# A change to a kernel

A Trainium2 kernel in raw Bass. Each change is traced through the code before it is run; then its result is given, and at the end why.

## The inputs

From the reference program:

~~~python
kernel_name = 'mk_vit_tower_d1_tok_img768_r4_592249'
~~~

The reference program's inputs, by name, type and shape:

~~~text
x: float32 [8, 3, 64, 64]
L0_tok_W0: float32 [64, 48]
L0_tok_b0: float32 [64]
L0_tok_W1: float32 [64, 192]
L0_tok_b1: float32 [64]
L0_tok_W2: float32 [64, 768]
L0_tok_b2: float32 [64]
L0_tok_Wf: float32 [192, 192]
L0_tok_bf: float32 [192]
L0_tok_idx0: int32 [4096]
L0_tok_idx1: int32 [1024]
L0_tok_idx2: int32 [256]
L0_attn_W_qkv: float32 [192, 576]
L0_attn_W_out: float32 [192, 192]
L0_attn_b_out: float32 [192]
L0_ffn_norm_scale: float32 [192]
L0_ffn_gate_w: float32 [16, 192]
L0_ffn_gate_b: float32 [16]
L0_ffn_mlp1_w: float32 [16, 768, 192]
L0_ffn_mlp1_b: float32 [16, 768]
L0_ffn_mlp2_w: float32 [16, 192, 384]
L0_ffn_mlp2_b: float32 [16, 192]
~~~

## The kernel

This version passes the check below. Parts that the changes do not touch are left out, as marked.

~~~python
import numpy as np
import concourse.bass as bass
from concourse import mybir
from contextlib import ExitStack
F32 = mybir.dt.float32
F16 = mybir.dt.float16
I32 = mybir.dt.int32
U32 = mybir.dt.uint32
ALU = mybir.AluOpType
ACT = mybir.ActivationFunctionType
AX = mybir.AxisListType
P = 128
NB, NTOK, D = 8, 256, 192
NT = NB * NTOK // P
ROWS = NB * NTOK
D1 = D - P
EMB, GP, CH = 64, 16, 3
HD = 16
NH, NH0 = D // HD, P // HD
HW = HD + 1
ND0 = NH0 * HW
NDW = NH * HW
QW = 2 * P
NE, TOPK, HID = 16, 4, 384
QT = ROWS // P
# ... lines 26 to 37 stand in the diff
SQ = 2.0 ** 9
LN_EPS, RMS_EPS, ATT_EPS = 1e-5, 1e-5, 1e-6
LIMIT, ALPHA = 7.0, 1.702
# ... lines 41 to 70 stand in the diff
        WA = sb("WA", [P, 2 * (QW + 2 * D) + 2 * D])
# ... lines 72 to 74 left out
        GW = sb("GW", [P, 2, NE])
# ... lines 76 to 82 stand in the diff
        mark = [0]
        def carve(shape, dt=F32, parts=P):
            n = 1
            for k in shape:
                n *= k
            words = n if dt != F16 else n // 2
            a = mark[0]
            mark[0] += words
            assert mark[0] <= RW, mark[0]
            v = R[0:parts, a:a + words]
            if dt != F32:
                v = v.bitcast(dt)
            if len(shape) == 1:
                return v
            names = "abcde"[:len(shape)]
            return v.rearrange("p (" + " ".join(names) + ") -> p " + " ".join(names),
                               **{names[k]: shape[k] for k in range(len(shape))})
# ... lines 100 to 134 left out
            return G1w, raw_c15, raw_d15
# ... lines 136 to 142 stand in the diff
        tail = mark[0]
        hnT = carve([2, 3, 256], F16)
        ek, rk, phk = carve([2, D]), carve([2, D]), carve([2, 2, D])
        vx = carve([2, 2, NDW])
# ... lines 147 to 179 stand in the diff
        bank = [pairs[(k + 1) // 2 % 4][:, (k + 1) % 2, :] for k in range(8)]
# ... lines 181 to 187 left out
        s_aw = sem("s_attention_weights_loaded")
        s_raw = [sem(f"s_expert_loaded{e}") for e in range(NE)]
        s_dup = sem("s_high_tails_doubled")
# ... lines 191 to 193 left out
        s_ms = sem("s_constants_set")
        s_h = sem("s_h_matmul"); s_he = sem("s_h_copied")
        s_dv = sem("s_vector_chain")
        s_hn = sem("s_hn"); s_hh = sem("s_hn_high"); s_hr = sem("s_hn_rows"); s_hnt = sem("s_hn_transposed"); s_hnte = sem("s_hnT_copied")
        s_kv = sem("s_kv"); s_q = sem("s_q"); s_ke = sem("s_k_parts"); s_qe = sem("s_q_parts")
        s_phk = sem("s_phi_k"); s_phq = sem("s_phi_q")
# ... lines 200 to 216 stand in the diff
        s_fin = sem("s_final")
        block = ctx.enter_context(nc.Block())
        def wait(eng, s, v):
# ... lines 220 to 225 stand in the diff
            sp.dma_start(C32[:, :], c32).then_inc(s_c, 16)
            sp.dma_start(C16[:, :], c16).then_inc(s_c, 16)
            sp.dma_start(srow_raw[:, :], sraw).then_inc(s_c, 16)
# ... lines 229 to 238 left out
            sp.dma_start(GB[:, :], gb).then_inc(s_aw, 16)
            sp.dma_start(WO[:, 0, :], wo[0:P, :]).then_inc(s_aw, 16)
            sp.dma_start(WO[0:D1 + 1, 1, :], wo[P:D + 1, :]).then_inc(s_aw, 16)
            load_expert(NE - 3)
            load_expert(NE - 2)
# ... lines 244 to 292 stand in the diff
            po.wait_ge(s_z, 1)
            po.memset(CT1[D1:D1 + 1, :], 1.0).then_inc(s_ms, 1)
            po.wait_ge(s_ms, 1)
            po.wait_ge(s_idx, 16)
            def take(dst, src, col, s):
                po.indirect_dma_start(out=dst, out_offset=None, in_=src,
                                      in_offset=bass.IndirectOffsetOnAxis(ap=idx_sb[:, col:col + 1], axis=0)).then_inc(s, 16)
# ... lines 300 to 303 left out
            for k in range(2):
# ... lines 305 to 360 stand in the diff
            po.wait_ge(s_fin, 16)
        chain = {}
        def link(eng, ins):
            chain["n"] = chain.get("n", 0) + 1
            ins.then_inc(s_dv, 1)
            eng.wait_ge(s_dv, chain["n"])
        @block.vector
        def _(ve):
# ... lines 369 to 430 left out
            ve.scalar_tensor_tensor(out=GS16[0:D1, 3, :], in0=GS[0:D1, 1, :], scalar=SQ, in1=GS16[0:D1, 2, :],
                                    op0=ALU.mult, op1=ALU.subtract).then_inc(s_al, 1)
# ... lines 433 to 435 left out
            copy_x0(1)
# ... lines 437 to 449 stand in the diff
                    ve.wait_ge(s_he, t // 2 + 1)
                    ins = ve.bn_stats(bst[:, t, :], h_all[:, t, :])
                link(ve, ins)
                for t in range(t0, t1):
# ... lines 454 to 460 stand in the diff
                for j in range(2):
# ... lines 462 to 500 left out
            def second_statistics(b):
# ... lines 502 to 507 left out
                ve.wait_ge(s_h2, b + 1)
# ... lines 509 to 514 stand in the diff
                wait(ve, s_th, b)
                for j in range(2):
                    ins = ve.tensor_scalar(tp[:, j, :], h_all[:, 2 * b + j, :], mv2[:, 2 * b + j, 0:1],
                                           rr[:, p, 1, j:j + 1], ALU.subtract, ALU.mult)
# ... lines 519 to 525 stand in the diff
                ve.wait_ge(s_ga, b + 1)
                ve.scalar_tensor_tensor(out=g_all[:, 2 * b:2 * b + 2, :],
                                        in0=bank[7][:, 384:416].rearrange("p (t e) -> p t e", t=2), scalar=1.0 / SQ,
                                        in1=GB[:, :].rearrange("p (t e) -> p t e", t=1).broadcast_to([P, 2, NE]),
                                        op0=ALU.mult, op1=ALU.add).then_inc(s_gc, 1)
            full = [P, 2, TOPK, NE]
            def choose(b):
# ... lines 533 to 543 left out
                link(ve, ve.tensor_tensor(oh[:, p], iota16.rearrange("p (a k e) -> p a k e", a=1, k=1).broadcast_to(full),
                                          ixf[:, :, :].rearrange("p t (k e) -> p t k e", e=1).broadcast_to(full), ALU.is_equal))
# ... lines 546 to 551 stand in the diff
                link(ve, ve.tensor_reduce(es[:, :], ew[:, p, :, :], AX.X, ALU.add))
                link(ve, ve.reciprocal(es[:, :], es[:, :]))
                link(ve, ve.scalar_tensor_tensor(out=ew[:, p, :, :], in0=ew[:, p, :, :], scalar=1.0 / (SA * S2),
                                                 in1=es[:, :].rearrange("p (t k) -> p t k", k=1).broadcast_to([P, 2, TOPK]),
# ... lines 556 to 602 stand in the diff
                if s + 2 < NB:
# ... lines 604 to 609 left out
                divide(s)
# ... lines 611 to 617 stand in the diff
                if s >= 2:
# ... lines 619 to 622 left out
                    choose(s - 2)
# ... lines 624 to 650 stand in the diff
            link(ve, ve.tensor_copy(cnt[:, 1, :], cnt_i))
            link(ve, ve.tensor_tensor_scan(cnt[:, 2, :], ones16[:, 0:NE], cnt[:, 1, :], 0.0, ALU.mult, ALU.add))
# ... lines 653 to 673 stand in the diff
# ... lines 674 to 697 left out
        def _(ac):
# ... lines 699 to 746 left out
            ac.activation(GS16[:, 2, :], GS[:, 1, :], ACT.Copy, scale=SQ).then_inc(s_ah, 1)
            high(13)
            high(14)
# ... lines 750 to 762 stand in the diff
                wait(ac, s_hnt, b - 1)
                ac.activation(hr[:, p, :, 0:D], hn, ACT.Copy).then_inc(s_hh, 1)
# ... lines 765 to 785 left out
            def copy_attT(b):
                ac.wait_ge(s_att_t, b + 1)
                wait(ac, s_o, b)
                ac.activation(attT[:, 0, :], bank[6][:, 0:256], ACT.Copy)
                ac.activation(attT[0:D1, 1, :], bank[6][0:D1, 256:512], ACT.Copy).then_inc(s_att, 1)
# ... lines 791 to 799 stand in the diff
                wait(ac, s_ga, b - 1)
                ac.activation(tpT[:, p, :, :].rearrange("p c n -> p (c n)"), tptb, ACT.Copy).then_inc(s_tpte, 1)
            def base(b):
# ... lines 803 to 806 left out
                ins.then_inc(s_base, 1)
# ... lines 808 to 824 stand in the diff
# ... lines 825 to 830 left out
# ... lines 831 to 852 stand in the diff
                ac.wait_ge(s_tr, t + 1)
                ac.activation(Ct[:, p, :, :], trs[p][:, 0:384].rearrange("p (c t) -> p c t", c=3), ACT.Copy)
                ac.activation(Cb[0:D1, p, :], trs[p][0:D1, 128:256], ACT.Copy).then_inc(s_tc, 1)
            def sigmoid(t):
                p = t % 2
                ac.wait_ge(s_l1, t + 1)
                ac.activation(sg[:, p, :], bank[1 + 2 * p][:, 0:HID], ACT.Sigmoid, scale=ALPHA / S1).then_inc(s_sg, 1)
            def high_half(t):
                p = t % 2
# ... lines 862 to 868 stand in the diff
                ac.activation(yv[:, t % 4, :], bank[5][:, 0:D], ACT.Copy,
                              scale=Gr32[:, t % RING, bass.ds(e + D, 1)]).then_inc(s_y, 1)
# ... lines 871 to 880 left out
        def _(pe):
# ... lines 882 to 915 left out
            for k in range(2):
                pe.wait_ge(s_by, 3 + k)
                for q in range(2):
# ... lines 919 to 925 left out
# ... lines 926 to 932 stand in the diff
                for j in range(2):
                    t = slice(P * (2 * b + j), P * (2 * b + j + 1))
                    o = bank[4 + b % 4][:, D * j:D * (j + 1)]
# ... lines 936 to 945 stand in the diff
                wait(pe, s_hnte, b)
# ... lines 947 to 951 left out
            def tp_transposes(b):
                p = b % 2
                pe.wait_ge(s_row, b + 1)
                wait(pe, s_gc, b)
# ... lines 956 to 962 stand in the diff
                pe.wait_ge(s_hnte, b + 1)
                wait(pe, s_ke, b)
# ... lines 965 to 985 left out
            def state(b):
# ... lines 987 to 993 stand in the diff
                    mm(a, phk[:, p, j, 0:P], vx[:, p, j, 0:ND0], start=False, stop=j == 1)
# ... lines 995 to 1039 left out
            def keep_busy(n):
                for _ in range(n):
                    mm(bank[1], ident16, W2s[:, 0, 0, 0:512], start=True, stop=True)
            def ranks(b):
# ... lines 1044 to 1051 left out
                mm(o[:, NE:2 * NE], ones16, Mx[:, 2 * b, :], start=False, stop=True).then_inc(s_rp, 1)
            def counts():
                pe.wait_ge(s_mr, NB)
                pe.wait_ge(s_ma, 2 * NB - 1)
                pe.wait_ge(s_ru, NB - 1)
# ... lines 1057 to 1073 stand in the diff
# ... lines 1074 to 1077 left out
                    tp_transposes(s - 2)
# ... lines 1079 to 1086 stand in the diff
                if s >= 2:
# ... lines 1088 to 1091 left out
            project(NB - 1)
# ... lines 1093 to 1120 stand in the diff
                pe.wait_ge(s_gr[t % RING], 16 * (t // RING + 1))
                wait(pe, s_tc, t - 1)
                for c in range(3):
# ... lines 1124 to 1130 stand in the diff
                e = experts[t]
                pe.wait_ge(s_tc, t + 1)
                wait(pe, s_u, t - 1)
# ... lines 1134 to 1172 left out
def kernel(x, L0_tok_W0, L0_tok_b0, L0_tok_W1, L0_tok_b1, L0_tok_W2, L0_tok_b2, L0_tok_Wf, L0_tok_bf,
# ... lines 1174 to 1185 left out
# ... lines 1186 to 1192 stand in the diff
# ... lines 1193 to 1208 left out
    sraw = _np.stack([ns[0:P], _np.concatenate([tail, one[0, D1:]]),
# ... lines 1210 to 1232 stand in the diff
    m1c = _np.concatenate([m1[:, P:D], b1[:, None], b1[:, None], pat, b2r, b2r], axis=1)
# ... lines 1234 to 1242 left out
    p1 = _np.tile(interpolation(64), (2, 1))
    m16 = interpolation(16)
# ... lines 1245 to 1254 stand in the diff
           for k, v in arrays.items()}
# ... lines 1256 to 1259 left out
~~~

## The check

Each version is built for the chip and then run in the instruction-level simulator with its race detector on. The run must end, and the outputs must be finite and agree with the reference within bounds. A version can fail by a data race, a semaphore race, a deadlock, NaN or inf, wrong values, a read of memory that it has not written, or a refusal by the build. The simulator fills memory that was never written with NaN and refuses most reads of bytes that still belong to an earlier tile. The race detector takes semaphore waits and drains, with what follows from them, as order. Queue order serves between TensorE's matmuls and transposes, except in the row-tile case below; on another engine it does not order a compute instruction's write after an earlier compute instruction's read, whatever the distance. It also counts as data races, when nothing orders them, two engines on one PSUM bank and 32-partition quadrant, reads included; two matmuls from different row tiles of one tiling mode into one bank and quadrant; and two Pool instructions in which different Q7 cores both read or both write the same 16 partitions, the cores being counted from each operand's start partition. A wait on an engine's compute instruction covers its earlier compute instructions. Most reads of SBUF or PSUM bytes last written under another tensor's name are refused, padding included.

## Change 1, to the kernel above

~~~diff
--- before.py
+++ after.py
@@ -26,12 +26,11 @@
 TILES = ROWS * TOPK // P + NE - 1
 STEPS = TILES
 RING = 8
-AHEAD = 6
-TAB = STEPS + 1
 ROWC = D1 + 5
-CAP = 2048
+CAP = ROWS + P
 HC = HID // P
-ROWT = D + D + 2 * NE
+ROWW = D + NE + 1
+BUFS = 4
 S1 = 2.0 ** 9
 S2 = 2.0 ** 9
 SA = 2.0 ** 9
@@ -41,30 +40,29 @@
 SIGMAX = float(1.0 / (1.0 + np.exp(-np.float64(LIMIT * ALPHA))))
 MAGIC = 1597463007.0
 def build(nc, x0, x1, x2, idx, w0t, w1t, w2t, wft, bcol, wqk, wo, gw, gb, m1a, m1c, m2, sraw,
-          c32, c16, p1, p2, out):
+          c32, c16, p1, p2, pads, out):
     with ExitStack() as ctx:
         def sb(name, shape, dt=F32):
             return ctx.enter_context(nc.sbuf_tensor(name, shape, dt))
         def sem(name):
             return ctx.enter_context(nc.semaphore(name))
-        t_dram = nc.dram_tensor("t_dram", [ROWS + P, ROWT // 2], F32, kind="Internal").ap()
+        xs = nc.dram_tensor("xs", [NE * CAP + P, ROWW], F32, kind="Internal").ap()
         acc_odd = nc.dram_tensor("acc_odd", [ROWS + P, D], F32, kind="Internal").ap()
         W1s = sb("W1s", [P, NE, 4, 2 * HID], F16)
         W2s = sb("W2s", [P, NE, 2, HC * D], F16)
-        C32 = sb("C32", [P, 128 + ND0 + 16 + 2 + NT + NE + 1])
-        C16 = sb("C16", [P, 128 * 3 + 256 + ND0 + 2 * NE + P], F16)
+        C32 = sb("C32", [P, 128 + ND0 + 16 + 2 + NE])
+        C16 = sb("C16", [P, 128 * 3 + ND0 + 2 * NE + P], F16)
         srow_raw = sb("srow_raw", [P, 4])
         srow = sb("srow", [P, 3])
         ident, bmask = C32[:, 0:128], C32[:, 128:128 + ND0]
         c0 = 128 + ND0
-        iota16, pcol, pcol_pad, idv = (C32[:, c0:c0 + NE], C32[:, c0 + 16:c0 + 17], C32[:, c0 + 17:c0 + 18],
-                                       C32[:, c0 + 18:c0 + 18 + NT])
-        emask, jcol = C32[:, c0 + 18 + NT:c0 + 18 + NT + NE], C32[:, c0 + 18 + NT + NE:c0 + 19 + NT + NE]
-        ident16, ustrict, ones16, iota256 = C16[:, 0:128], C16[:, 128:256], C16[:, 256:384], C16[:, 384:640]
-        den16 = C16[:, 640:640 + ND0]
-        base16 = C16[:, 640 + ND0:640 + ND0 + 2 * NE]
-        bcol16 = C16[0:ROWC, 640 + ND0 + 2 * NE:640 + ND0 + 2 * NE + P]
-        idx_sb = sb("idx_sb", [P, 42], I32)
+        iota16, pcol, offcol, capb = (C32[:, c0:c0 + NE], C32[:, c0 + 16:c0 + 17], C32[:, c0 + 17:c0 + 18],
+                                      C32[:, c0 + 18:c0 + 18 + NE])
+        ident16, ustrict, ones16 = C16[:, 0:128], C16[:, 128:256], C16[:, 256:384]
+        den16 = C16[:, 384:384 + ND0]
+        base16 = C16[:, 384 + ND0:384 + ND0 + 2 * NE]
+        bcol16 = C16[0:ROWC, 384 + ND0 + 2 * NE:384 + ND0 + 2 * NE + P]
+        idx_sb = sb("idx_sb", [P, 42 + NT], I32)
         WF0 = sb("WF0", [P, D])
         WF1 = sb("WF1", [D1 + 1, D])
         BC = sb("BC", [P, 2])
@@ -76,7 +74,7 @@
         GS = sb("GS", [P, 2, NE])
         GS16 = sb("GS16", [P, 4, NE], F16)
         GB = sb("GB", [P, NE])
-        lz = sb("lz", [P, 208])
+        lz = sb("lz", [P, D])
         h_all = sb("h_all", [P, NT, D])
         RW = 11136
         R = sb("R", [P, RW])
@@ -136,7 +134,7 @@
         mark[0] = 0
         bst, mv, mv2 = carve([NT, 6]), carve([NT, 2]), carve([NT, 2])
         rs1, ve1 = carve([NT]), carve([NT])
-        nw = carve([3, NT])
+        nw = carve([NT])
         vv, rr = carve([2, 2, 2]), carve([2, 2, 2])
         nw2 = carve([2, 3, 4])
         hn, hr = carve([2, D]), carve([2, 2, 2 * D], F16)
@@ -147,33 +145,29 @@
         eq, rq, phq = carve([2 * 256]), carve([2 * 256]), carve([2, 256])
         kvm = carve([NDW])
         assert mark[0] <= RW - 2 * ROWS
-        rows32 = carve([2, 2, D])
-        rows = rows32.rearrange("p s t n -> p (s t n)").bitcast(F16).rearrange("p (s t n) -> p s t n", s=2, t=2)
+        rowb = carve([BUFS, 2, ROWW])
+        rows = rowb.rearrange("p s t n -> p (s t n)").bitcast(F16).rearrange("p (s t n) -> p s t n", s=BUFS, t=2)
         att, zz = carve([2, D]), carve([2, 2 * NH])
         attT = carve([2, 256])
         tp = carve([2, D])
-        tpT = carve([2, 3, 256], F16)
         g_all = carve([NT, NE])
-        Boh = WA[:, 0:1024].bitcast(F16).rearrange("p (n c) -> p n c", n=8)
+        tpT = WA[:, 0:768].bitcast(F16).rearrange("p (s c n) -> p s c n", s=2, c=3)
         oh = WA[:, 1024:1280].rearrange("p (s t k e) -> p s t k e", s=2, t=2, k=TOPK)
-        Aoh = carve([8, P], F16)
         mx8, ix8 = carve([2, 8]), carve([2, 8], U32)
         ixf, ew, es = carve([2, TOPK]), carve([2, 2, TOPK]), carve([2])
-        ohw, combs = carve([2, TOPK, NE]), carve([2, 2, NE])
+        ohw = carve([2, TOPK, NE])
         Mx, Mall = carve([NT, NE], F16), carve([NB, NE], F16)
-        sl_i, sl, slf = carve([3, 8], I32), carve([2, 8], F16), carve([8])
-        Lsum = carve([2 * P])
+        sl_i = carve([BUFS, 8], I32)
         mark[0] = tail
-        cnt_i, cnt, tt_e = carve([NE], I32), carve([5, NE]), carve([4])
-        Sel, lpad, LiT = carve([2, TAB], F16), carve([TAB]), carve([2 * P], F16)
+        cnt_i, cnt, tt_e = carve([NE], I32), carve([6, NE]), carve([6])
         mark[0] = 4 * D
         Ct, Cb = carve([2, 3, P], F16), carve([2, P], F16, parts=67)
         sg, lin, uu, av = (carve([2, HID]) for _ in range(4))
         ah, al = carve([2, HID], F16), carve([2, HID], F16)
         yv = carve([4, D])
-        Li = sb("Li", [P, TAB], I32)
-        tab = sb("tab", [1, P], I32)
-        Grw = carve([RING * ROWT // 2])
+        tab = sb("tab", [1, 2, P], I32)
+        prow = sb("prow", [1, NE], I32)
+        Grw = carve([RING * ROWW])
         Gr = Grw.bitcast(F16).rearrange("p (s n) -> p s n", s=RING)
         Gr32 = Grw.rearrange("p (s n) -> p s n", s=RING)
         pairs = [ctx.enter_context(nc.psum_tensor(f"pair{k}", [P, 2, 512], F32)) for k in range(4)]
@@ -200,17 +194,17 @@
         s_stt = sem("s_state"); s_kvm = sem("s_state_masked"); s_nd = sem("s_num_den"); s_atr = sem("s_att_rows"); s_att_t = sem("s_att_transposed")
         s_att = sem("s_attT_copied"); s_o = sem("s_attention_out"); s_h2 = sem("s_h2")
         s_tp = sem("s_tp"); s_th = sem("s_high_rows"); s_tpt = sem("s_tp_transposed"); s_tpte = sem("s_tpT_copied")
-        s_ga = sem("s_gate"); s_row = sem("s_rows_ready"); s_rowd = [sem(f"s_rows_stored{k}") for k in range(2)]
+        s_ga = sem("s_gate"); s_row = sem("s_rows_ready")
         s_z = sem("s_zero_rows"); s_zd = sem("s_zeros_stored")
-        s_mv = sem("s_second_statistics"); s_rr = sem("s_second_roots"); s_po = sem("s_gpsimd_chain")
+        s_mv = sem("s_second_statistics"); s_rr = sem("s_second_roots")
         s_gs = sem("s_gate_weights_scaled"); s_gc = sem("s_gates_copied"); s_ah = sem("s_attention_weights_high"); s_al = sem("s_attention_weights_low")
-        s_nx = sem("s_top_negated"); s_ex = sem("s_top_exp"); s_cb = sem("s_comb_ready"); s_cbd = [sem(f"s_comb_stored{k}") for k in range(2)]
+        s_nx = sem("s_top_negated"); s_ex = sem("s_top_exp"); s_cb = sem("s_comb_ready")
         s_mr = sem("s_members"); s_ma = sem("s_members_summed"); s_rp = sem("s_rank"); s_ru = sem("s_rank_used"); s_sl = sem("s_slots")
-        s_oha = sem("s_onehot_tile"); s_ohs = sem("s_onehot_scaled"); s_ohb = sem("s_onehot_row"); s_ohu = sem("s_onehot_used")
-        s_sel = sem("s_selection"); s_la = sem("s_list_added"); s_li = sem("s_list_selected")
+        s_idr = sem("s_row_numbers"); s_sct = [sem(f"s_rows_scattered{k}") for k in range(BUFS)]
+        s_cn = sem("s_counts"); s_pr = sem("s_pad_starts"); s_pad = sem("s_pads_stored")
         s_base = sem("s_base"); s_based = sem("s_base_stored")
         s_tabt = sem("s_table_columns"); s_tabp = sem("s_table_row"); s_tab = sem("s_table_ready")
-        s_gr = [sem(f"s_tile_gathered{k}") for k in range(RING)]
+        s_gr = [sem(f"s_tile_loaded{k}") for k in range(RING)]
         s_tr = sem("s_tile_transposed"); s_tc = sem("s_tile_copied"); s_l1 = sem("s_hidden"); s_sg = sem("s_sigmoid")
         s_lin = sem("s_linear_clipped"); s_u = sem("s_gated"); s_a = sem("s_a"); s_at = sem("s_a_transposed"); s_ahi = sem("s_a_high"); s_alo = sem("s_a_low")
         s_l2 = sem("s_y"); s_y = sem("s_y_weighted"); s_sc = [sem(f"s_scattered{k}") for k in range(2)]
@@ -220,6 +214,11 @@
             if v > 0:
                 eng.wait_ge(s, v)
         NCONST = 3 * 16
+        def store_pads(eng, experts):
+            eng.wait_ge(s_pr, 1)
+            for e in experts:
+                a = eng.value_load(prow[0:1, e:e + 1], min_val=0, max_val=NE * CAP - P)
+                eng.dma_start(xs[bass.ds(a, P), :], pads).then_inc(s_pad, 16)
         @block.sync
         def _(sp):
             sp.dma_start(idx_sb[:, :], idx).then_inc(s_idx, 16)
@@ -244,49 +243,27 @@
             sp.wait_ge(s_by, 2)
             sp.wait_ge(s_x, 6)
             load_expert(NE - 1)
+            sp.wait_ge(s_lo, NE)
+            sp.dma_start(W1s[D1:P, :, 2, :], W1s[0:D1, :, 2, :]).then_inc(s_dup, 16)
             sp.wait_ge(s_z, 1)
             for t in range(NT + 1):
-                sp.dma_start(acc_odd[t * P:(t + 1) * P, :], lz[:, 0:D]).then_inc(s_zd, 16)
-            sp.dma_start(out[ROWS:ROWS + P, :], lz[:, 0:D]).then_inc(s_zd, 16)
-            sp.dma_start(t_dram[ROWS:ROWS + P, :], lz[:, 0:ROWT // 2]).then_inc(s_zd, 16)
-            sp.wait_ge(s_lo, NE)
-            sp.dma_start(W1s[D1:P, :, 2, :], W1s[0:D1, :, 2, :]).then_inc(s_dup, 16)
-            tv = t_dram[0:ROWS, :].rearrange("(t p) n -> p t n", p=P)
+                sp.dma_start(acc_odd[t * P:(t + 1) * P, :], lz[:, :]).then_inc(s_zd, 16)
+            sp.dma_start(out[ROWS:ROWS + P, :], lz[:, :]).then_inc(s_zd, 16)
+            sp.dma_start(xs[NE * CAP:NE * CAP + P, :], pads).then_inc(s_pad, 16)
             ov = out[0:ROWS, :].rearrange("(t p) n -> p t n", p=P)
-            for b in range(NB + 1):
-                if b < NB:
-                    sp.wait_ge(s_row, b + 1)
-                    sp.dma_start(tv[:, 2 * b:2 * b + 2, 0:D], rows32[:, b % 2, :, :]).then_inc(s_rowd[b % 2], 16)
-                    sp.wait_ge(s_base, b + 1)
-                    sp.dma_start(ov[:, 2 * b:2 * b + 2, :], h_all[:, 2 * b:2 * b + 2, :]).then_inc(s_based, 16)
-                if b >= 1:
-                    c = b - 1
-                    sp.wait_ge(s_cb, c + 1)
-                    sp.dma_start(tv[:, 2 * c:2 * c + 2, D:D + NE], combs[:, c % 2, :, :]).then_inc(s_cbd[c % 2], 16)
-        def roots(eng, b, then):
-            p = b % 2
-            var, mean = mv2[:, 2 * b:2 * b + 2, 1], mv2[:, 2 * b:2 * b + 2, 0]
-            f = "p a t -> p (a t)"
-            y, v = rr[:, p, :, :].rearrange(f), vv[:, p, :, :].rearrange(f)
-            s0, s1, s2 = nw2[:, p, 0, :], nw2[:, p, 1, :], nw2[:, p, 2, :]
-            then(eng.tensor_scalar(vv[:, p, 0, :], var, LN_EPS, None, ALU.add))
-            then(eng.tensor_scalar(s0[:, 0:2], vv[:, p, 0, :], RMS_EPS, None, ALU.mult))
-            then(eng.tensor_tensor(vv[:, p, 1, :], s0[:, 0:2], var, ALU.add))
-            then(eng.tensor_scalar(y.bitcast(I32), v.bitcast(I32), -0.5, MAGIC, ALU.mult, ALU.add))
-            for _ in range(3):
-                then(eng.tensor_tensor(s0, y, y, ALU.mult))
-                then(eng.tensor_tensor(s1, s0, v, ALU.mult))
-                then(eng.tensor_scalar(s2, s1, -0.5, 1.5, ALU.mult, ALU.add))
-                then(eng.tensor_tensor(y, y, s2, ALU.mult))
-            then(eng.tensor_tensor(s0[:, 0:2], mean, rr[:, p, 0, :], ALU.mult))
-            eng.tensor_scalar(s1[:, 0:2], s0[:, 0:2], -1.0, None, ALU.mult)
-            eng.tensor_scalar(s2[:, 0:2], rr[:, p, 0, :], 1.0, None, ALU.add).then_inc(s_rr, 1)
-        def onehot_row(eng, b):
-            eng.wait_ge(s_sl, b + 1)
-            wait(eng, s_ohu, b)
-            for n in range(8):
-                ins = eng.tensor_scalar(Boh[:, n, :], iota256, slf[:, n:n + 1], None, ALU.is_equal)
-            ins.then_inc(s_ohb, 1)
+            for b in range(NB):
+                sp.wait_ge(s_base, b + 1)
+                sp.dma_start(ov[:, 2 * b:2 * b + 2, :], h_all[:, 2 * b:2 * b + 2, :]).then_inc(s_based, 16)
+            store_pads(sp, range(0, NE // 2))
+            sp.wait_ge(s_tab, 1)
+            sp.wait_ge(s_pad, 16 * (NE + 1))
+            for k in range(BUFS):
+                sp.wait_ge(s_sct[k], 16 * 8 * NB // BUFS)
+            for t in range(STEPS):
+                off = sp.value_load(tab[0:1, 1, t:t + 1], min_val=0, max_val=NE * CAP)
+                if t >= RING:
+                    sp.wait_ge(s_sc[t % 2], 16 * ((t - RING) // 2 + 1))
+                sp.dma_start(Gr32[:, t % RING, :], xs[bass.ds(off, P), :]).then_inc(s_gr[t % RING], 16)
         @block.gpsimd
         def _(po):
             po.memset(lz[:, :], 0.0).then_inc(s_z, 1)
@@ -305,56 +282,37 @@
                 for j in range(16):
                     q = 16 * k + j
                     take(G0w[:, 24 * q:24 * (q + 1)], x0, q, s_g0[k])
-            po.wait_ge(s_he, NB)
+            po.wait_ge(s_h, 1)
+            po.wait_ge(s_lo, NE)
             po.memset(vx[:, :, :, :], 1.0).then_inc(s_ms, 1)
             po.wait_ge(s_ms, 2)
+            po.wait_ge(s_h, NB)
             po.memset(attT[D1:D1 + 1, 1, :], 1.0).then_inc(s_ms, 1)
             po.wait_ge(s_ms, 3)
             po.memset(Mall[:, 0, :], 0.0).then_inc(s_ma, 1)
-            def members(b):
-                po.wait_ge(s_mr, b + 1)
-                po.wait_ge(s_ma, 2 * b + 1)
-                po.tensor_tensor(Mall[:, b + 1, :], Mall[:, b, :], Mx[:, 2 * b, :], ALU.add).then_inc(s_ma, 1)
-                po.wait_ge(s_ma, 2 * b + 2)
-                po.tensor_tensor(Mall[:, b + 1, :], Mall[:, b + 1, :], Mx[:, 2 * b + 1, :], ALU.add).then_inc(s_ma, 1)
-            links = [0]
-            def then(ins):
-                links[0] += 1
-                ins.then_inc(s_po, 1)
-                po.wait_ge(s_po, links[0])
-            for s in range(1, NB + 1):
-                b = s - 1
-                po.wait_ge(s_mv, b + 1)
-                wait(po, s_row, b - 1)
-                wait(po, s_base, b - 1)
-                roots(po, b, then)
-                if s >= 3:
-                    members(s - 3)
-                    onehot_row(po, s - 3)
-            members(NB - 2)
-            onehot_row(po, NB - 2)
+            for b in range(NB):
+                q = b % BUFS
+                po.wait_ge(s_sl, b + 1)
+                po.tensor_copy(rowb[:, q, :, D + NE:D + NE + 1].bitcast(I32),
+                               idx_sb[:, 42 + 2 * b:42 + 2 * b + 2].rearrange("p (t n) -> p t n", n=1)).then_inc(s_idr, 1)
+                po.wait_ge(s_idr, b + 1)
+                for j in range(2):
+                    for k in range(TOPK):
+                        n = TOPK * j + k
+                        po.indirect_dma_start(out=xs, out_offset=bass.IndirectOffsetOnAxis(ap=sl_i[:, q, n:n + 1], axis=0),
+                                              in_=rowb[:, q, j, :], in_offset=None).then_inc(s_sct[q], 16)
             po.wait_ge(s_tab, 1)
-            po.wait_ge(s_rowd[0], 16 * NB // 2)
-            po.wait_ge(s_rowd[1], 16 * NB // 2)
-            po.wait_ge(s_cbd[0], 16 * NB // 2)
-            po.wait_ge(s_cbd[1], 16 * NB // 2)
-            po.wait_ge(s_zd, 16 * (NT + 3))
-            def gather(t):
-                po.indirect_dma_start(out=Gr32[:, t % RING, :], out_offset=None, in_=t_dram,
-                                      in_offset=bass.IndirectOffsetOnAxis(ap=Li[:, t:t + 1], axis=0)).then_inc(s_gr[t % RING], 16)
-            for t in range(AHEAD):
-                gather(t)
-                if t == 0:
-                    po.memset(Cb[D1:67, :, :], 1.0).then_inc(s_ms, 1)
+            for k in range(BUFS):
+                po.wait_ge(s_sct[k], 16 * 8 * NB // BUFS)
+            po.memset(Cb[D1:67, :, :], 1.0).then_inc(s_ms, 1)
+            po.wait_ge(s_zd, 16 * (NT + 2))
             po.wait_ge(s_based, 16 * NB)
             for t in range(STEPS):
                 po.wait_ge(s_y, t + 1)
                 wait(po, s_sc[t % 2], 16 * (t // 2))
-                po.indirect_dma_start(out=(out, acc_odd)[t % 2],
-                                      out_offset=bass.IndirectOffsetOnAxis(ap=Li[:, t:t + 1], axis=0),
+                li = Gr32[:, t % RING, D + NE:D + NE + 1].bitcast(I32)
+                po.indirect_dma_start(out=(out, acc_odd)[t % 2], out_offset=bass.IndirectOffsetOnAxis(ap=li, axis=0),
                                       in_=yv[:, t % 4, :], in_offset=None, compute_op=ALU.add).then_inc(s_sc[t % 2], 16)
-                if t + AHEAD < STEPS:
-                    gather(t + AHEAD)
             for k in range(2):
                 po.wait_ge(s_sc[k], 16 * ((STEPS + 1 - k) // 2))
             po.dma_start(out[0:ROWS, :], acc_odd[0:ROWS, :], accum_op=ALU.add, max_dma_last_dim=4096).then_inc(s_fin, 16)
@@ -437,13 +395,12 @@
             copy_level0(1)
             low(15)
             ve.wait_ge(s_lo, NE)
-            def rsqrt(y, v, s0, s1, s2):
+            def rsqrt(y, v, s0):
                 link(ve, ve.tensor_scalar(y.bitcast(I32), v.bitcast(I32), -0.5, MAGIC, ALU.mult, ALU.add))
                 for _ in range(3):
-                    link(ve, ve.tensor_tensor(s0, y, y, ALU.mult))
-                    link(ve, ve.tensor_tensor(s1, s0, v, ALU.mult))
-                    link(ve, ve.tensor_scalar(s2, s1, -0.5, 1.5, ALU.mult, ALU.add))
-                    link(ve, ve.tensor_tensor(y, y, s2, ALU.mult))
+                    link(ve, ve.scalar_tensor_tensor(out=s0, in0=y, scalar=-0.5, in1=v, op0=ALU.mult, op1=ALU.mult))
+                    link(ve, ve.tensor_tensor(s0, s0, y, ALU.mult))
+                    link(ve, ve.scalar_tensor_tensor(out=y, in0=s0, scalar=1.5, in1=y, op0=ALU.add, op1=ALU.mult))
             def first_statistics(b0, b1):
                 t0, t1 = 2 * b0, 2 * b1
                 for t in range(t0, t1):
@@ -454,7 +411,7 @@
                     ins = ve.bn_aggr(mv[:, t, :], bst[:, t, :])
                 link(ve, ins)
                 link(ve, ve.tensor_scalar(ve1[:, t0:t1], mv[:, t0:t1, 1], LN_EPS, None, ALU.add))
-                rsqrt(rs1[:, t0:t1], ve1[:, t0:t1], nw[:, 0, t0:t1], nw[:, 1, t0:t1], nw[:, 2, t0:t1])
+                rsqrt(rs1[:, t0:t1], ve1[:, t0:t1], nw[:, t0:t1])
             def normalise(b):
                 p = b % 2
                 wait(ve, s_hr, b)
@@ -509,6 +466,21 @@
                 for j in range(2):
                     ins = ve.bn_aggr(mv2[:, 2 * b + j, :], bst[:, 2 * b + j, :])
                 ins.then_inc(s_mv, 1)
+            def roots(b):
+                p = b % 2
+                var, mean = mv2[:, 2 * b:2 * b + 2, 1], mv2[:, 2 * b:2 * b + 2, 0]
+                f = "p a t -> p (a t)"
+                y, v = rr[:, p, :, :].rearrange(f), vv[:, p, :, :].rearrange(f)
+                s0, s1, s2 = nw2[:, p, 0, :], nw2[:, p, 1, :], nw2[:, p, 2, :]
+                ve.wait_ge(s_mv, b + 1)
+                wait(ve, s_base, b - 1)
+                link(ve, ve.tensor_scalar(vv[:, p, 0, :], var, LN_EPS, None, ALU.add))
+                link(ve, ve.scalar_tensor_tensor(out=vv[:, p, 1, :], in0=vv[:, p, 0, :], scalar=RMS_EPS, in1=var,
+                                                 op0=ALU.mult, op1=ALU.add))
+                rsqrt(y, v, s0)
+                ve.scalar_tensor_tensor(out=s1[:, 0:2], in0=mean, scalar=-1.0, in1=rr[:, p, 0, :],
+                                        op0=ALU.mult, op1=ALU.mult)
+                ve.tensor_scalar(s2[:, 0:2], rr[:, p, 0, :], 1.0, None, ALU.add).then_inc(s_rr, 1)
             def second_norm(b):
                 p = b % 2
                 ve.wait_ge(s_rr, b + 1)
@@ -519,7 +491,7 @@
                 ins.then_inc(s_tp, 1)
             def low_rows(b):
                 ve.wait_ge(s_th, b + 1)
-                r2 = rows[:, b % 2, :, :]
+                r2 = rows[:, b % BUFS, :, :]
                 ve.tensor_tensor(r2[:, :, D:D + D1], tp[:, :, P:D], r2[:, :, P:D], ALU.subtract)
                 ve.tensor_tensor(r2[:, :, D + D1:2 * D], tp[:, :, 0:P], r2[:, :, 0:P], ALU.subtract).then_inc(s_row, 1)
             def gates(b):
@@ -546,6 +518,12 @@
                 with nc.allow_low_precision(reason="sums of zeros and one one are exact"):
                     ve.tensor_reduce(Mx[:, 2 * b:2 * b + 2, :], oh[:, p].rearrange("p t k e -> p t e k"), AX.X,
                                      ALU.add).then_inc(s_mr, 1)
+                if b < NB - 1:
+                    ve.wait_ge(s_mr, b + 1)
+                    ve.wait_ge(s_ma, 2 * b + 1)
+                    ve.tensor_tensor(Mall[:, b + 1, :], Mall[:, b, :], Mx[:, 2 * b, :], ALU.add).then_inc(s_ma, 1)
+                    ve.wait_ge(s_ma, 2 * b + 2)
+                    ve.tensor_tensor(Mall[:, b + 1, :], Mall[:, b + 1, :], Mx[:, 2 * b + 1, :], ALU.add).then_inc(s_ma, 1)
             def weights(b):
                 p = b % 2
                 ve.wait_ge(s_ex, b + 1)
@@ -556,47 +534,25 @@
                                                  op0=ALU.mult, op1=ALU.mult))
                 link(ve, ve.tensor_tensor(ohw[:, :, :, :], oh[:, p],
                                           ew[:, p, :, :].rearrange("p t (k e) -> p t k e", e=1).broadcast_to(full), ALU.mult))
-                wait(ve, s_cbd[p], 16 * (b // 2))
-                ve.tensor_reduce(combs[:, p, :, :], ohw[:, :, :, :].rearrange("p t k e -> p t e k"), AX.X,
+                ve.tensor_reduce(rowb[:, b % BUFS, :, D:D + NE], ohw[:, :, :, :].rearrange("p t k e -> p t e k"), AX.X,
                                  ALU.add).then_inc(s_cb, 1)
                 ve.wait_ge(s_cb, b + 1)
-            def add_list(b):
-                ve.wait_ge(s_ohu, b + 1)
-                part = bank[4][:, 256:512]
-                if b == 0:
-                    ve.tensor_copy(Lsum, part).then_inc(s_la, 1)
-                elif b < NB - 1:
-                    ve.wait_ge(s_la, b)
-                    ve.tensor_tensor(Lsum, Lsum, part, ALU.add).then_inc(s_la, 1)
-                else:
-                    ve.wait_ge(s_la, b)
-                    ve.tensor_tensor(LiT, Lsum, part, ALU.add).then_inc(s_la, 1)
             def slots(b):
                 p = b % 2
                 ve.wait_ge(s_rp, b + 1)
                 ranks = bank[5][:, 416:416 + 2 * NE].rearrange("p (t k e) -> p t k e", t=2, k=1).broadcast_to(full)
                 ve.tensor_tensor(ohw[:, :, :, :], oh[:, p], ranks, ALU.mult).then_inc(s_ru, 1)
                 ve.wait_ge(s_ru, b + 1)
-                with nc.allow_low_precision(reason="whole numbers below 32768"):
-                    link(ve, ve.tensor_reduce(sl_i[:, 0, :].rearrange("p (t k) -> p t k", t=2), ohw[:, :, :, :], AX.X, ALU.add))
-                ve.tensor_single_scalar(sl_i[:, 1, :], sl_i[:, 0, :], 8, ALU.logical_shift_right)
-                link(ve, ve.tensor_single_scalar(sl_i[:, 2, :], sl_i[:, 0, :], 255, ALU.bitwise_and))
-                wait(ve, s_ohb, b)
-                ve.tensor_copy(slf, sl_i[:, 2, :])
-                ve.tensor_copy(sl[:, :, :], sl_i[:, 1:3, :]).then_inc(s_sl, 1)
-            def onehot_tile(b):
+                with nc.allow_low_precision(reason="whole numbers below 65536"):
+                    ve.tensor_reduce(sl_i[:, b % BUFS, :].rearrange("p (t k) -> p t k", t=2), ohw[:, :, :, :], AX.X,
+                                     ALU.add).then_inc(s_sl, 1)
                 ve.wait_ge(s_sl, b + 1)
-                if b >= 1:
-                    add_list(b - 1)
-                ve.tensor_tensor(Aoh[:, :, :], iota256[:, 0:P].rearrange("p (n c) -> p n c", n=1).broadcast_to([P, 8, P]),
-                                 sl[:, 0, :].rearrange("p (n c) -> p n c", c=1).broadcast_to([P, 8, P]),
-                                 ALU.is_equal).then_inc(s_oha, 1)
             first_statistics(0, 2)
             normalise(0)
             low_normal(0)
             normalise(1)
             low_normal(1)
-            first_statistics(2, NB)
+            first_statistics(2, 4)
             phi_k(0)
             phi_q(0)
             for s in range(NB):
@@ -611,7 +567,10 @@
                 if s >= 3:
                     weights(s - 3)
                     slots(s - 3)
-                    onehot_tile(s - 3)
+                if s >= 1:
+                    roots(s - 1)
+                if s == 0:
+                    first_statistics(4, NB)
                 if s + 1 < NB:
                     phi_k(s + 1)
                     phi_q(s + 1)
@@ -624,27 +583,22 @@
                 if s >= 1:
                     low_rows(s - 1)
             second_statistics(NB - 1)
+            roots(NB - 1)
             choose(NB - 3)
+            second_norm(NB - 1)
             weights(NB - 3)
             slots(NB - 3)
-            onehot_tile(NB - 3)
-            second_norm(NB - 1)
+            low_rows(NB - 1)
             gates(NB - 2)
-            low_rows(NB - 1)
             choose(NB - 2)
             weights(NB - 2)
             slots(NB - 2)
             gates(NB - 1)
             choose(NB - 1)
-            onehot_tile(NB - 2)
+            ve.wait_ge(s_cn, 1)
+            ve.tensor_tensor(prow[:, :], bank[5][0:1, 448:448 + NE], capb[0:1, :], ALU.add).then_inc(s_pr, 1)
             weights(NB - 1)
             slots(NB - 1)
-            onehot_tile(NB - 1)
-            wait(ve, s_ohu, NB - 1)
-            ve.tensor_tensor(Boh[:, :, :], iota256.rearrange("p (n c) -> p n c", n=1).broadcast_to([P, 8, 256]),
-                             sl[:, 1, :].rearrange("p (n c) -> p n c", c=1).broadcast_to([P, 8, 256]),
-                             ALU.is_equal).then_inc(s_ohb, 1)
-            ve.wait_ge(s_rp, NB)
             link(ve, ve.tensor_scalar(cnt[:, 0, :], bank[5][:, 448:448 + NE], 127.0, None, ALU.add))
             link(ve, ve.tensor_copy(cnt_i, cnt[:, 0, :]))
             link(ve, ve.tensor_single_scalar(cnt_i, cnt_i, 7, ALU.logical_shift_right))
@@ -653,21 +607,17 @@
             ve.tensor_scalar(cnt[:, 4, :], cnt[:, 2, :], pcol, None, ALU.is_le)
             link(ve, ve.tensor_tensor(cnt[:, 3, :], cnt[:, 2, :], cnt[:, 1, :], ALU.subtract))
             ve.tensor_reduce(tt_e[:, 0:1], cnt[:, 4, :], AX.X, ALU.add)
-            link(ve, ve.tensor_tensor(cnt[:, 0, :], cnt[:, 3, :], emask, ALU.mult))
-            ve.tensor_scalar(tt_e[:, 1:2], tt_e[:, 0:1], float(NE - 1), None, ALU.min).then_inc(s_tabt, 1)
-            link(ve, ve.tensor_reduce(tt_e[:, 2:3], cnt[:, 0, :], AX.X, ALU.add))
-            link(ve, ve.tensor_tensor(tt_e[:, 2:3], tt_e[:, 2:3], jcol, ALU.add))
-            link(ve, ve.tensor_scalar(tt_e[:, 3:4], tt_e[:, 2:3], 1.0, None, ALU.add))
-            for k in range(2):
-                ins = ve.tensor_scalar(Sel[:, k, :], iota256[:, 0:TAB], tt_e[:, 2 + k:3 + k], None, ALU.is_equal)
-            ins.then_inc(s_sel, 1)
+            link(ve, ve.scalar_tensor_tensor(out=cnt[:, 5, :], in0=cnt[:, 3, :], scalar=float(-P), in1=capb,
+                                             op0=ALU.mult, op1=ALU.add))
+            ve.tensor_scalar(cnt[:, 0, :], iota16, tt_e[:, 0:1], None, ALU.is_equal)
+            ve.tensor_scalar(tt_e[:, 1:2], tt_e[:, 0:1], float(NE - 1), None, ALU.min)
+            link(ve, ve.tensor_scalar(tt_e[:, 4:5], tt_e[:, 0:1], float(NE), None, ALU.is_lt))
+            link(ve, ve.tensor_tensor(cnt[:, 0, :], cnt[:, 0, :], cnt[:, 5, :], ALU.mult))
+            link(ve, ve.tensor_reduce(tt_e[:, 3:4], cnt[:, 0, :], AX.X, ALU.add))
+            link(ve, ve.tensor_scalar(tt_e[:, 3:4], tt_e[:, 3:4], offcol, None, ALU.add))
+            ve.tensor_scalar(tt_e[:, 2:3], tt_e[:, 3:4], tt_e[:, 4:5], float(NE * CAP), ALU.mult, ALU.add).then_inc(s_tabt, 1)
             ve.wait_ge(s_tabp, 1)
-            ve.tensor_copy(tab[:, :], bank[2][0:1, 0:P])
-            add_list(NB - 1)
-            ve.wait_ge(s_li, 1)
-            link(ve, ve.tensor_scalar(lpad, bank[3][:, 0:TAB], 0.0, pcol_pad, ALU.is_equal, ALU.mult))
-            ve.scalar_tensor_tensor(out=Li[:, :], in0=bank[3][:, 0:TAB], scalar=-1.0, in1=lpad,
-                                    op0=ALU.add, op1=ALU.add).then_inc(s_tab, 1)
+            ve.tensor_copy(tab.rearrange("p a t -> p (a t)"), bank[2][0:1, 0:2 * P]).then_inc(s_tab, 1)
             def gated(t):
                 p = t % 2
                 ve.wait_ge(s_l1, t + 1)
@@ -750,13 +700,12 @@
             high(15)
             copy_x0(1)
             copy_level0(1)
-            for b in range(NB):
+            def copy_h(b):
                 ac.wait_ge(s_h, b + 1)
                 if b == 2:
                     ac.wait_ge(s_lo, NE - 1)
                 ac.activation(h_all[:, 2 * b:2 * b + 2, :], bank[4 + b % 4][:, 0:2 * D].rearrange("p (t n) -> p t n", t=2),
                               ACT.Copy).then_inc(s_he, 1)
-            ac.wait_ge(s_ms, 3)
             def high_normal(b):
                 p = b % 2
                 ac.wait_ge(s_hn, b + 1)
@@ -791,9 +740,8 @@
             def high_rows(b):
                 p = b % 2
                 ac.wait_ge(s_tp, b + 1)
-                wait(ac, s_rowd[p], 16 * (b // 2))
-                wait(ac, s_tpt, b - 1)
-                ac.activation(rows[:, p, :, 0:D], tp, ACT.Copy).then_inc(s_th, 1)
+                wait(ac, s_sct[b % BUFS], 16 * 8 * (b // BUFS))
+                ac.activation(rows[:, b % BUFS, :, 0:D], tp, ACT.Copy).then_inc(s_th, 1)
             def copy_tpT(b):
                 p = b % 2
                 ac.wait_ge(s_tpt, b + 1)
@@ -808,17 +756,17 @@
             def exp_top(b):
                 ac.wait_ge(s_nx, b + 1)
                 ac.activation(ew[:, b % 2, :, :], ew[:, b % 2, :, :], ACT.Exp).then_inc(s_ex, 1)
-            def scale_onehot(b):
-                ac.wait_ge(s_oha, b + 1)
-                for j in range(2):
-                    a = Aoh[:, TOPK * j:TOPK * (j + 1), :]
-                    ins = ac.activation(a, a, ACT.Copy, scale=idv[:, 2 * b + j:2 * b + j + 1])
-                ins.then_inc(s_ohs, 1)
+            for b in range(6):
+                copy_h(b)
             high_normal(0)
+            copy_h(6)
             high_normal(1)
+            copy_h(7)
             copy_hnT(0)
+            ac.wait_ge(s_ms, 2)
             kv_parts(0)
             q_parts(0)
+            ac.wait_ge(s_ms, 3)
             for s in range(NB):
                 if s + 2 < NB:
                     high_normal(s + 2)
@@ -831,22 +779,18 @@
                 if s + 1 < NB:
                     kv_parts(s + 1)
                     q_parts(s + 1)
-                if s >= 3:
-                    scale_onehot(s - 3)
                 copy_attT(s)
                 if s >= 1:
                     high_rows(s - 1)
                     base(s - 1)
             copy_tpT(NB - 2)
             exp_top(NB - 3)
-            scale_onehot(NB - 3)
             high_rows(NB - 1)
             base(NB - 1)
             copy_tpT(NB - 1)
             exp_top(NB - 2)
             exp_top(NB - 1)
-            scale_onehot(NB - 2)
-            scale_onehot(NB - 1)
+            store_pads(ac, range(NE // 2, NE))
             ac.wait_ge(s_ms, 4)
             def copy_tile(t):
                 p = t % 2
@@ -862,7 +806,7 @@
                 ac.wait_ge(s_at, t + 1)
                 ac.activation(ah[:, p, :], bank[6][:, 0:HID], ACT.Copy, scale=SA / (S1 * S1)).then_inc(s_ahi, 1)
             def weighted(t):
-                e = ac.value_load(tab[0:1, t:t + 1], min_val=0, max_val=NE - 1)
+                e = ac.value_load(tab[0:1, 0, t:t + 1], min_val=0, max_val=NE - 1)
                 ac.wait_ge(s_l2, t + 1)
                 if t >= 4:
                     ac.wait_ge(s_sc[t % 2], 16 * ((t - 4) // 2 + 1))
@@ -926,7 +870,7 @@
                     mm(l0bank[q][0:EMB, :], W0T, X0T[:, q, :], start=True, stop=True).then_inc(s_x, 1)
             pe.wait_ge(s_xe, 10)
             pe.wait_ge(s_xa, 8)
-            for b in range(NB):
+            def embed(b):
                 wait(pe, s_he, b - 3)
                 if b == 3:
                     pe.wait_ge(s_xa, 12)
@@ -936,10 +880,6 @@
                     mm(o, CT0[:, t], WF0[:, :], start=True, stop=False)
                     ins = mm(o, CT1[:, t], WF1[:, :], start=False, stop=True)
                 ins.then_inc(s_h, 1)
-            pe.wait_ge(s_aw, 16 * 5)
-            pe.wait_ge(s_al, 1)
-            pe.wait_ge(s_he, NB)
-            pe.wait_ge(s_ms, 3)
             def hn_transposes(b):
                 p = b % 2
                 pe.wait_ge(s_hr, b + 1)
@@ -956,7 +896,7 @@
                 for j in range(2):
                     for c in range(3):
                         ins = pe.transpose(tptb[:, 256 * c + P * j:256 * c + P * (j + 1)],
-                                           rows[:, p, j, P * c:P * (c + 1)], ident16)
+                                           rows[:, b % BUFS, j, P * c:P * (c + 1)], ident16)
                 ins.then_inc(s_tpt, 1)
             def kv(b):
                 p = b % 2
@@ -987,7 +927,6 @@
                 p = b % 2
                 pe.wait_ge(s_phk, b + 1)
                 wait(pe, s_kvm, b)
-                wait(pe, s_la, b - 4)
                 a, c = bank[4][:, 0:ND0], bank[4][0:D1, ND0:NDW]
                 mm(a, ones16[0:1, :], den16[0:1, :], start=True, stop=False)
                 for j in range(2):
@@ -1057,17 +996,17 @@
                 o = bank[5][:, 448:448 + NE]
                 mm(o, ones16, Mall[:, NB - 1, :], start=True, stop=False)
                 mm(o, ones16, Mx[:, NT - 2, :], start=False, stop=False)
-                mm(o, ones16, Mx[:, NT - 1, :], start=False, stop=True)
-            def onehots(b):
-                pe.wait_ge(s_ohs, b + 1)
-                pe.wait_ge(s_ohb, b + 1)
-                wait(pe, s_la, b)
-                for n in range(8):
-                    ins = mm(bank[4][:, 256:512], Aoh[:, n, :], Boh[:, n, :], start=n == 0, stop=n == 7)
-                ins.then_inc(s_ohu, 1)
+                mm(o, ones16, Mx[:, NT - 1, :], start=False, stop=True).then_inc(s_cn, 1)
+            for b in range(6):
+                embed(b)
             hn_transposes(0)
+            embed(6)
+            embed(7)
+            pe.wait_ge(s_aw, 16 * 5)
+            pe.wait_ge(s_al, 1)
             kv(0)
             query(0)
+            pe.wait_ge(s_he, NB)
             for s in range(NB):
                 state(s)
                 if s >= 1:
@@ -1079,8 +1018,6 @@
                 if s >= 3:
                     ranks(s - 3)
                 num_den(s)
-                if s >= 4:
-                    onehots(s - 4)
                 if s + 1 < NB:
                     kv(s + 1)
                     query(s + 1)
@@ -1093,28 +1030,20 @@
             tp_transposes(NB - 2)
             ranks(NB - 3)
             gate(NB - 2)
-            onehots(NB - 4)
-            keep_busy(12)
+            keep_busy(16)
             tp_transposes(NB - 1)
             keep_busy(4)
             ranks(NB - 2)
             gate(NB - 1)
-            onehots(NB - 3)
-            keep_busy(8)
+            keep_busy(12)
             counts()
             ranks(NB - 1)
-            onehots(NB - 2)
             keep_busy(8)
-            onehots(NB - 1)
-            keep_busy(6)
             pe.wait_ge(s_tabt, 1)
-            mm(bank[2][0:1, 0:P], tt_e[:, 1:2], ident, start=True, stop=True).then_inc(s_tabp, 1)
-            pe.wait_ge(s_la, NB)
-            pe.wait_ge(s_sel, 1)
             for k in range(2):
-                ins = mm(bank[3][:, 0:TAB], LiT[:, P * k:P * (k + 1)], Sel[:, k, :], start=k == 0, stop=k == 1)
-            ins.then_inc(s_li, 1)
-            keep_busy(16)
+                ins = mm(bank[2][0:1, P * k:P * (k + 1)], tt_e[:, 1 + k:2 + k], ident, start=True, stop=True)
+            ins.then_inc(s_tabp, 1)
+            keep_busy(40)
             pe.wait_ge(s_dup, 16)
             pe.wait_ge(s_tab, 1)
             def tile_transposes(t):
@@ -1124,7 +1053,7 @@
                     ins = pe.transpose(trs[t % 2][:, P * c:P * (c + 1)], Gr[:, t % RING, P * c:P * (c + 1)], ident16)
                 ins.then_inc(s_tr, 1)
             def expert(t):
-                return bass.ds(pe.value_load(tab[0:1, t:t + 1], min_val=0, max_val=NE - 1), 1)
+                return bass.ds(pe.value_load(tab[0:1, 0, t:t + 1], min_val=0, max_val=NE - 1), 1)
             experts = {}
             def hidden(t):
                 p = t % 2
@@ -1186,7 +1115,8 @@
     i0 = A(L0_tok_idx0).reshape(2, 128, 16).transpose(1, 0, 2).reshape(128, 32)
     i1 = A(L0_tok_idx1).reshape(64, 2, 8).transpose(1, 0, 2).reshape(128, 8)
     i2 = A(L0_tok_idx2).reshape(16, 8, 2).transpose(1, 0, 2).reshape(128, 2)
-    idx = _np.concatenate([i0, i1, i2], axis=1)
+    ids = _np.arange(ROWS, dtype=i0.dtype).reshape(NT, P).T
+    idx = _np.concatenate([i0, i1, i2, ids], axis=1)
     wft = _np.concatenate([A(L0_tok_Wf).T, A(L0_tok_bf)[None]], axis=0)
     b0, b1_, b2_ = A(L0_tok_b0), A(L0_tok_b1), A(L0_tok_b2)
     bcol = _np.stack([_np.concatenate([b0, b1_]), _np.concatenate([b2_, b2_])], axis=1)
@@ -1210,23 +1140,20 @@
                       _np.concatenate([tail, one[1, D1:]]), _np.concatenate([tail, tail])], axis=1)
     r = _np.arange(P)
     c0 = 128 + ND0
-    c32 = _np.zeros((P, c0 + 19 + NT + NE), f32)
+    c32 = _np.zeros((P, c0 + 18 + NE), f32)
     c32[:, 0:128] = _np.eye(P)
     c32[:, 128:c0] = (r[:, None] // HD) == (_np.arange(ND0)[None, :] // HW)
     c32[:, c0:c0 + NE] = _np.arange(NE)
     c32[:, c0 + 16] = r
-    c32[:, c0 + 17] = ROWS + 1 + r
-    c32[:, c0 + 18:c0 + 18 + NT] = r[:, None] + P * _np.arange(NT) + 1
-    c32[:, c0 + 18 + NT:c0 + 18 + NT + NE] = (r[:, None] // 8) == _np.arange(NE)[None, :]
-    c32[:, c0 + 18 + NT + NE] = 2 * (r % 8)
-    c16 = _np.zeros((P, 640 + ND0 + 2 * NE + P), _np.float16)
+    c32[:, c0 + 17] = P * r - NE * CAP
+    c32[:, c0 + 18:c0 + 18 + NE] = CAP * _np.arange(NE)
+    c16 = _np.zeros((P, 384 + ND0 + 2 * NE + P), _np.float16)
     c16[:, 0:128] = _np.eye(P)
     c16[:, 128:256] = r[:, None] < r[None, :]
     c16[:, 256:384] = 1
-    c16[:, 384:640] = _np.arange(256)
-    c16[:, 640:640 + ND0] = _np.arange(ND0) % HW == HD
-    c16[:, 640 + ND0:640 + ND0 + 2 * NE] = CAP * (_np.arange(2 * NE) % NE)
-    c16[D1 + 3:ROWC, 640 + ND0 + 2 * NE:] = SA
+    c16[:, 384:384 + ND0] = _np.arange(ND0) % HW == HD
+    c16[:, 384 + ND0:384 + ND0 + 2 * NE] = CAP * (_np.arange(2 * NE) % NE)
+    c16[D1 + 3:ROWC, 384 + ND0 + 2 * NE:] = SA
     pat = _np.zeros((NE, 1, 2 * HID), f32)
     pat[:, 0, HID:] = 1
     b2r = _np.concatenate([A(L0_ffn_mlp2_b), _np.zeros((NE, 2 * HID - D), f32)], axis=1)[:, None]
@@ -1245,10 +1172,12 @@
     p2 = _np.zeros((P, 512), f32)
     for q in range(8):
         p2[16 * q:16 * q + 16, 256 * (q % 2):256 * (q % 2) + 256] = m16
+    pads = _np.zeros((P, ROWW), f32)
+    pads[:, D + NE] = (ROWS + r).astype(_np.int32).view(f32)
     arrays = {"x0": x0, "x1": x1, "x2": x2, "idx": idx, "w0t": A(L0_tok_W0).T, "w1t": A(L0_tok_W1).T,
               "w2t": A(L0_tok_W2).T, "wft": wft, "bcol": bcol, "wqk": wqk, "wo": wo,
               "gw": gw, "gb": gb, "m1a": m1[:, 0:P], "m1c": m1c, "m2": m2,
-              "sraw": sraw, "c32": c32, "c16": c16, "p1": p1, "p2": p2}
+              "sraw": sraw, "c32": c32, "c16": c16, "p1": p1, "p2": p2, "pads": pads}
     arrays = {k: _np.ascontiguousarray(v) for k, v in arrays.items()}
     nc = _bacc.Bacc("TRN2", target_bir_lowering=False, num_devices=1)
     aps = {k: nc.dram_tensor(f"in_{k}", v.shape, _mybir.dt.from_np(v.dtype), kind="ExternalInput").ap()
~~~

### Trace

1. Hunks in order.
- Constants: `CAP` 2048→2176, `ROWW`=209, `BUFS`=4.
- `build`: DRAM `xs` [34944,209] replaces `t_dram`; `C32`, `C16` shrink; `idx_sb` 58 columns; `lz` [P,192].
- Carving: `nw` [16]; `rowb` [4,2,209]; `tpT` moves to `WA[:,0:768]`; `sl_i` [4,8]; `tab` [1,2,P]; `prow`; `Grw` 1672 words.
- Semaphores: new `s_idr`, `s_sct[4]`, `s_cn`, `s_pr`, `s_pad`.
- Sync: `store_pads`, tile loads from `xs`.
- Pool: memsets of `vx`, `attT` wait earlier; row ids and scatters; `Cb` memset; scatter index from `Gr32`.
- Vector: `rsqrt`, `roots`, members, `weights` into `rowb`, `slots`, schedule, table.
- Scalar: `copy_h` interleaved, `high_rows` waits, `store_pads`.
- Tensor: `embed` interleaved, `counts`, two table matmuls in bank 2.
- Host: `ids`, `c32`, `c16`, `pads`.

2. Counts. `s_pad`: 1 + 8 + 8 = 17 DMAs, waited `16*(NE+1)`. `s_zd`: 17 + 1 = 18 = `NT+2`. `s_sct[q]`: two batches of 8, 256 = `16*8*8//4`. `s_ma`: memset 1, then b=0..6 add two each, 15 = `2*NB-1`. `s_ms`: CT1 1, `vx` 2, `attT` 3, `Cb` 4. All match.

3. Reuse of `rowb[q]`. `high_rows(b)` waits `s_sct[b%4] >= 128*(b//4)`: b=0..3 none, b=4..7 wait 128. Is 128 ambiguous? Batch b's scatters need `s_sl>=b+1`, downstream of `high_rows(b)`, so only batch b-4's eight increments can reach it. `low_rows(b)` waits `s_th`, `weights(b)` and `slots(b)` follow it on Vector, so words 0..207 and `sl_i[q]` are covered. The id copy follows `po.wait_ge(s_sl, b + 1)`. The removed `wait(ac, s_tpt, b - 1)`: the transposes of b-4 precede gate, `s_sl`, scatter, `s_sct`; closed by the same wait. Deadlock? `high_rows(4)` in s=5 needs `slots(0)` at s=3; `high_rows(7)` needs `slots(3)` at s=6. Both come earlier.

4. Scatter reads all 209 words: 0..191 (`s_th`, `s_row`), 192..207 (`s_cb` waited in `weights`), 208 (`s_idr`). The `s_sl` wait covers earlier Vector instructions. Fully written.

5. Slot values. `base16` is fp16 holding 2176·e = 128·17e, 17e ≤ 255: exact. Ranks < 2048 < `CAP`; destinations unique. Pads start at `CAP*e+count`, end ≤ `CAP*e+2176`; largest start 32640+2048 = 34688 = `NE*CAP-P`, inside `max_val`. Pads and scatters run concurrently on disjoint rows: scatters below count, pads from count. An indirect destination is named as all of `xs`; whether the detector goes by rows actually written the Trainium skill does not say. The 8 scatters of a batch depend on the same point.

6. Table. For tile r: `tt_e0` = expert e, offset = (−128·start + CAP·e + 128r − 34816)·valid + 34816 = CAP·e + 128(r − start), or 34816 for unused tiles, which the `xs[NE*CAP:]` pad store fills. Tiles read rows below ceil(count/128)·128 < count+128: written. `tt_e0` is read after a `link` on a later instruction; `cnt[:,0]` rewrite follows the linked copy that read it. `tt_e[:,1]` is covered by `s_tabt`. Two `start=True` matmuls into bank 2 clear bits only; nothing accumulates.

7. Tile loads. Load t waits `s_tab`, `s_pad`, `s_sct`; t=8 waits `s_sc[0]>=16`, t=9 `s_sc[1]>=16`, t=78 `s_sc[0]>=16*36`, scatter 70. Could scatter 2 fill load 8's wait? Scatter 2 is issued only after `wait(po, s_sc[0], 16)`, so values step by whole DMAs. Scatter t-8 follows `s_y`, so the transposes, `weighted` scale and index read of the slot are done. `Grw` aliases earlier regions: 768 + 384 + 128 + 3072 + 768 + 768 = 5888, end 7560 < 11136. It may overlap `rowb`; the `s_sct` waits at 256 and `s_tab` close that. fp16 view offsets are 836 bytes per slot, aligned.

8. Bank 5. Vector reads `bank[5][0:1, 448:464]` after `s_cn`, while Tensor issues `ranks(NB - 1)` directly after `counts()`, writing `bank[5][:, 416:448]` (the region `slots` reads). Same bank, quadrant 0. Does anything order them? `counts()` increments `s_cn` on its last matmul. The next Tensor instructions are those of `ranks(7)`; its waits stand in lines 1044 to 1051, left out. The semaphores it can name are existing ones, since the hunk leaves it unchanged: `s_mr`≥8, `s_ma`≥15, `s_ru`≥7 are already met in `counts()`, and Vector raises them before the `s_cn` wait. After the `prow` instruction Vector raises `s_pr` (new, waited only in `store_pads`), then `s_dv`, `s_cb`, then `s_ru`=8, which itself needs `s_rp>=8` from `ranks(7)`. `s_cb` lost its only outside waiter on Sync; in the old order `weights(7)` also came after `choose(7)`, but `ranks(b)` at step s is not tied to it by any printed line. The old code read the counts only after `ve.wait_ge(s_rp, NB)`; the new early read sits before any such wait. The Trainium skill, "PSUM — Partial Sum Buffer", states that two engines on one bank and quadrant collide even on disjoint columns. The read and the `ranks(7)` matmuls are unordered: a bank conflict on every schedule. The later read into `cnt[:,0]` is safe: `slots(7)` waits `s_rp>=8`.

9. Early phase. `embed(6)`, `embed(7)` use `bank[6]`, `bank[7]` and wait `s_he>=3,4`; `hn_transposes(0)` sits before them, and `kv(0)`, `query(0)` now run before `s_he>=8`. Their banks and the `tptb`/transposition banks are in lines left out. `copy_h(7)` precedes `copy_hnT(0)`, and `kv(0)` waits `s_hnte>=1`, which covers all copies. `copy_h(6)` could overlap `hn_transposes(0)` if those use bank 6; not decidable. The `vx` memset after `s_h>=1` and `s_lo>=16` aliases early staging in lines left out. `attT` lies beyond `RW-2*ROWS` near `CT0/CT1`; `s_h>=8` closes it. `rowb` is first written far later. Deadlock: `copy_h(6)` needs `embed(6)`, after `hn_transposes(0)`, needing `s_hr`, from `low_normal(0)`, which follows `high_normal(0)`, and that stands before `copy_h(6)`; no cycle.

10. `tpT` in `WA[:,0:768]` overwrites raw weights, as `Boh` did; first write at `copy_tpT(0)`, downstream of `pe.wait_ge(s_al, 1)`. Disjoint from `oh` at 1024.

11. `roots` on Vector. `rsqrt`: s0 = −0.5·y·v·y, y = (s0+1.5)·y: correct Newton step, each linked. `s_base>=b-1` covers Scalar's reads of `nw2[p]` before its rewrite; `rr[p]` rewrite: the `second_norm(b-2)` read is covered by later links. The dropped `s_row` wait is implied. `s_mv>=b+1` needs `second_statistics(b)` earlier in the loop, in lines left out; the tail order shows it first.

12. `Cb` memset waits `s_tab` and `s_sct`; Scalar waits `s_ms>=4`. `cnt` is still carved from `tail`. `prow` int32 output from fp32 add of whole numbers is exact.

13. Weighing. Counts, slots and table hold. Build risks (Scalar `value_load` DMA offsets, bitcast index) and step 9 aliasing are possible but unshown. The bank 5 conflict of step 8 follows from printed lines and is unordered on every schedule. The forecast is a data race.

Verdict before the run: it fails with a data race (chance of passing: 10 in 100).

### Result

The version failed with a data race.

~~~text
PsumBankConflict: PSUM bank conflict (core 0): DVE READ(pair3) and the earlier PE WRITE(pair3) both use PSUM bank 6, partitions 0-31, and nothing orders them: the earlier instruction is PE instruction #655 and engine DVE is only synchronized with PE instructions through #650.
Prior Instruction I-7284 :  PE Matmult out=[dt.float32@pair3_set+432:[[1024, 128], [1, 16]]] in=[dt.float16@R_set+19628:[[22272, 128], [1, 16]], dt.float16@C16_set+256:[[680, 128], [1, 128]]] start_tensor_calc=False stop_tensor_calc=True tile_size=(128, 128) tile_position=(0, 0)  update:S[s_rank]++1
Current Instruction I-3238 : DVE TensorTensor wait:S[s_counts]>=1 out=[dt.int32@prow_set:[[16, 1], [1, 16]]] in=[dt.float32@pair3_set+448:[[1024, 1], [1, 16]], dt.float32@C32_set+282:[[298, 1], [1, 16]]] op=AluOpType.add  update:S[s_pad_starts]++1
~~~

## Trying a fix

Step 8 found this fault: I-3238 is the early `prow` read at pair3+448, and I-7284, PE #655, is the last matmul of `ranks(NB - 1)` at pair3+432. Tensor must wait for `s_pr` before those ranks; that keeps the early pad starts.

~~~diff
--- before.py
+++ after.py
@@ -1038,4 +1038,5 @@
             keep_busy(12)
             counts()
+            pe.wait_ge(s_pr, 1)
             ranks(NB - 1)
             keep_busy(8)
~~~

The `prow` read waits for `s_cn`, and `ranks(NB - 1)` now waits for that read, so both directions are ordered. No cycle appears: Vector reaches `prow` with needs that Tensor met earlier, and `slots(NB - 1)` comes after it. `s_pr` has one increment. What remains is the phase this fault hid: dynamic pad stores beside scatters on `xs`, tile loads and table values. These traced clean, so passing is likelier than not. Chance of passing: 72 in 100.

The patched version passed the check.

The run confirms that the wait on `s_pr` closes the conflict and that nothing hidden behind it fails the check; the patched version was not run on a chip. The patch cures the fault and gives up only the overlap of `ranks(NB - 1)` with the read. "Tensor must wait for `s_pr`" is too strong: Vector could wait for `s_rp` at `NB` before the read. "These traced clean" is false for `xs`, which step 5 left open.

## Why change 1 failed

The rule is in the Trainium skill, "PSUM — Partial Sum Buffer": two engines on one bank and quadrant collide even on disjoint columns. The original kernel read the counts only after `ve.wait_ge(s_rp, NB)`, which covered the last ranks' matmuls.

A chip would be harmed whenever the two accesses overlap: the skill gives status 1004 and mostly wrong read data, here the pad start rows (not run).

The trace in hindsight. The forecast was right. Step 8 decided it and holds: it named the pair that the message reports.

Step 8 rested on the unprinted waits of `ranks`; the message confirms that its matmuls can run before the read, with nothing ordering them. Step 11 relied on the unprinted position of `second_statistics(b)`. Step 9 is wrong that `copy_h(6)` could overlap `hn_transposes(0)`: it waits for `s_h` at 7, which `embed(6)` raises after those transposes, and a wait on a compute instruction covers the engine's earlier compute instructions. Step 9 left banks and the `vx` aliasing undecided, and step 5 left the detector's treatment of `xs` open. The patched version keeps all those lines and passes, so these doubts and the build risks of step 13 are settled for this check only.

To carry over. When a PSUM read is added or moved earlier behind a new semaphore, list the other engines' accesses to the same bank and quadrant, whatever the columns, that this semaphore does not cover, beginning with the matmuls issued after the incrementing one. Check that something orders each of them before or after the read.
